# A change to a kernel

A Trainium2 kernel in raw Bass. Each change is traced through the code before it is run; then its result is given, and at the end why.

## The inputs

The reference program's inputs, by name, type and shape:

~~~text
dense_ctx: float32 [512, 16]
ids: int32 [512, 39]
tbl_0: float32 [125000, 16]
tbl_1: float32 [125000, 16]
tbl_2: float32 [125000, 16]
tbl_3: float32 [12500, 16]
tbl_4: float32 [12500, 16]
tbl_5: float32 [12500, 16]
tbl_6: float32 [125000, 16]
tbl_7: float32 [12500, 16]
tbl_8: float32 [125000, 16]
tbl_9: float32 [12500, 16]
tbl_10: float32 [1250, 16]
tbl_11: float32 [12500, 16]
tbl_12: float32 [125000, 16]
tbl_13: float32 [1000, 16]
tbl_14: float32 [12500, 16]
tbl_15: float32 [125000, 16]
tbl_16: float32 [12500, 16]
tbl_17: float32 [125000, 16]
tbl_18: float32 [125000, 16]
tbl_19: float32 [125000, 16]
tbl_20: float32 [125000, 16]
tbl_21: float32 [125000, 16]
tbl_22: float32 [125000, 16]
tbl_23: float32 [125000, 16]
tbl_24: float32 [1250, 16]
tbl_25: float32 [1000, 16]
tbl_26: float32 [1250, 16]
tbl_27: float32 [1000, 16]
tbl_28: float32 [1000, 16]
tbl_29: float32 [12500, 16]
tbl_30: float32 [12500, 16]
tbl_31: float32 [1000, 16]
tbl_32: float32 [1000, 16]
tbl_33: float32 [1000, 16]
tbl_34: float32 [1250, 16]
tbl_35: float32 [1000, 16]
tbl_36: float32 [1000, 16]
tbl_37: float32 [1000, 16]
tbl_38: float32 [12500, 16]
W_top1: float32 [400, 512]
b_top1: float32 [512]
W_top2: float32 [512, 256]
b_top2: float32 [256]
W_top3: float32 [256, 1]
L0_rec_W0: float32 [128, 1521]
L0_rec_b0: float32 [128]
L0_rec_W1: float32 [128, 4992]
L0_rec_b1: float32 [128]
L0_rec_W2: float32 [128, 4992]
L0_rec_b2: float32 [128]
~~~

## The kernel

This version passes the check below.

~~~python
from contextlib import ExitStack
import concourse.bass as bass
from concourse import mybir
B, F, D, H = 512, 39, 16, 128
P = 128
COLS = 512
TILES_PER_GROUP = COLS // P
GROUPS = B * D // COLS
TILES = GROUPS * TILES_PER_GROUP
GB = COLS // D
TB = P // D
QUARTERS = B // P
FD = F * D
J1 = F + 1
SHIFTS = F // 2 + 1
PER_BLOCK = P // F
BLOCKS = -(-SHIFTS // PER_BLOCK)
ROWS = [F * min(PER_BLOCK, SHIFTS - PER_BLOCK * b) for b in range(BLOCKS)]
PAIRS = PER_BLOCK * F
STACK = 2 * F
UNITS = COLS // H
CHUNKS = -(-F // UNITS)
WIDTH = [min(UNITS, F - UNITS * c) for c in range(CHUNKS)]
T_BANKS = 5
ACT_CHUNKS = [0, 1, 3, 5, 7, 9]
DVE_CHUNKS = [c for c in range(CHUNKS) if c not in ACT_CHUNKS]
NA, ND = len(ACT_CHUNKS), len(DVE_CHUNKS)
RED = 4
HR = H // RED
X0_COPIES = 3
W2_SLOT = 3
W2_LOADS = -(-F // W2_SLOT)
W2_SLOTS = 3
SMALL_LOADS = 8
TOP_LOADS = 6
PIECES = [(0, 3), (3, 4)]
FOLD = 8
TOP1, TOP2 = 512, 256
M1, M2 = TOP1 // P, TOP2 // P
SEL_AT = [5 + 4 * b for b in range(BLOCKS)]
PAIR_AT = [p + 4 for p in SEL_AT]
AHEAD = 15
GATHERS = (3, 2, 2, 3)
STORE_AT = 10
G_AT = 5
G_COPY_AT = 7
BIAS_AT = 5
X1_LO_AT = 37
Z0_AT = 39
SUM_AT = (1, 3, 5, 7)
def tower_program(nc, ids, tables, dense_t, pair_a, pair_b, w1, w2, b0, b1, b2,
                  top1, top_b1, top2, top_b2, top3, select, consts, out):
    f32, f32r, i32 = mybir.dt.float32, mybir.dt.float32r, mybir.dt.int32
    ALU = mybir.AluOpType
    ACT = mybir.ActivationFunctionType
    AX = mybir.AxisListType
    ctx = ExitStack()
    with ctx:
        def sb(name, shape, dt=f32):
            return ctx.enter_context(nc.sbuf_tensor(name, shape, dt))
        def pb(name, shape):
            return ctx.enter_context(nc.psum_tensor(name, shape, f32))
        def sem(name):
            return ctx.enter_context(nc.semaphore(name))
        idx = sb("idx", [P, QUARTERS * F], i32)
        emb = sb("emb", [P, 2, FD])
        emb_dram = nc.dram_tensor("emb_scratch", (B, FD), f32, kind="Internal").ap()
        rep = sb("rep", [PAIRS, COLS])
        stack = sb("stack", [STACK, COLS], f32r)
        x0t = sb("x0t", [P, TILES_PER_GROUP, J1])
        diag = sb("diag", [P, 2, TB, J1])
        pairs = sb("pairs", [PAIRS, 2, COLS])
        x1 = sb("x1", [P, COLS])
        x1_hi = sb("x1_hi", [P, COLS], f32r)
        x1_lo = sb("x1_lo", [P, COLS], f32r)
        prod = sb("prod", [P, 2, J1, H])
        x2 = sb("x2", [P, 2, H])
        G = sb("G", [P, J1, B])
        w1_hi = sb("w1_hi", [P, F * H], f32r)
        w1_lo = sb("w1_lo", [P, F * H], f32r)
        w2_ring = sb("w2_ring", [P, W2_SLOTS, W2_SLOT * H])
        w_pair = sb("w_pair", [PAIRS, BLOCKS * H])
        sel = sb("sel", [STACK, BLOCKS * PAIRS + J1], f32r)
        mask_low = sb("mask_low", [P, TB + 1])
        mask = mask_low[:, 0:TB]
        low_rows = mask_low[0:STACK, TB:TB + 1]
        z0 = sb("z0", [P, B])
        bias = sb("bias", [P, 2 + M1 + M2])
        bias16 = sb("bias16", [P, 1])
        w3 = sb("w3", [P, M2])
        flat_g = G[:, :, :].rearrange("p j b -> p (j b)")
        w1_raw = flat_g[:, 0:F * H]
        at = F * H
        pair_a_raw = flat_g[0:PAIRS, at:at + BLOCKS * H]
        at += BLOCKS * H
        pair_b_raw = flat_g[0:PAIRS, at:at + BLOCKS * H]
        at += BLOCKS * H
        sel_raw = flat_g[0:STACK, at:at + BLOCKS * PAIRS + J1]
        flat_p = prod[:, :, :, :].rearrange("p a j h -> p (a j h)")
        wt1 = flat_p[:, 0:4 * TOP1].rearrange("p (c n) -> p c n", c=4)
        wt2 = flat_p[:, 4 * TOP1:4 * TOP1 + M1 * TOP2].rearrange("p (c n) -> p c n", c=M1)
        at = 4 * TOP1 + M1 * TOP2
        h1 = flat_p[:, at:at + M1 * B].rearrange("p (c n) -> p c n", c=M1)
        at += M1 * B
        h2 = flat_p[:, at:at + M2 * B].rearrange("p (c n) -> p c n", c=M2)
        at += M2 * B
        z2 = flat_p[:, at:at + B]
        dense = flat_p[0:D, at + B:at + 2 * B]
        y = flat_p[0:1, at + 2 * B:at + 3 * B]
        t_bank = [pb(f"t_bank{i}", [P, COLS]) for i in range(T_BANKS)]
        sel_bank = pb("sel_bank", [P, COLS])
        x1_bank = pb("x1_bank", [P, COLS])
        small_bank = pb("small_bank", [P, COLS])
        g_psum = small_bank[:, 0:TB * J1].rearrange("p (b j) -> p b j", b=TB)
        x0t_psum = t_bank[(CHUNKS - 1) % T_BANKS][:, WIDTH[-1] * H:WIDTH[-1] * H + J1]
        ids_loaded = sem("ids_loaded")
        w_loaded = sem("w_loaded")
        small_loaded = sem("small_loaded")
        ones_set = sem("ones_set")
        bias16_ready = sem("bias16_ready")
        gathered = [sem(f"gathered{q}") for q in range(QUARTERS)]
        emb_stored = [sem(f"emb_stored{q}") for q in range(QUARTERS)]
        w_split_hi = sem("w_split_hi")
        w_split_lo = sem("w_split_lo")
        sel_ready = sem("sel_ready")
        w_pair_ready = sem("w_pair_ready")
        x0_loaded = sem("x0_loaded")
        stack_hi = sem("stack_hi")
        stack_lo = sem("stack_lo")
        x0t_mm = sem("x0t_mm")
        x0t_ready = sem("x0t_ready")
        sel_mm = sem("sel_mm")
        pair_ready = sem("pair_ready")
        pair_mm = sem("pair_mm")
        x1_ready = sem("x1_ready")
        x1_hi_ready = sem("x1_hi_ready")
        x1_lo_ready = sem("x1_lo_ready")
        z0_ready = sem("z0_ready")
        t_mm = sem("t_mm")
        act_scaled = sem("act_scaled")
        dve_scaled = sem("dve_scaled")
        summed = sem("summed")
        folded = sem("folded")
        diag_ready = sem("diag_ready")
        g_mm = sem("g_mm")
        g_copied = sem("g_copied")
        w2_loaded = [sem(f"w2_loaded{i}") for i in range(W2_SLOTS)]
        w2_used = sem("w2_used")
        z2_ready = sem("z2_ready")
        top_loaded = sem("top_loaded")
        top_mm = sem("top_mm")
        h_ready = sem("h_ready")
        y_ready = sem("y_ready")
        y_stored = sem("y_stored")
        block = ctx.enter_context(nc.Block())
        def scaled_before(t, c):
            tile, chunk = (t, c - T_BANKS) if c >= T_BANKS else (t - 1, c - T_BANKS + CHUNKS)
            if chunk in ACT_CHUNKS:
                return act_scaled, tile * NA + (ACT_CHUNKS.index(chunk) + 1)
            return dve_scaled, tile * ND + (DVE_CHUNKS.index(chunk) + 1)
        @block.sync
        def _(sp):
            sp.dma_start(idx[:, :].rearrange("p (q f) -> p q f", q=QUARTERS),
                         ids.rearrange("(q p) f -> p q f", p=P)).then_inc(ids_loaded, 16)
            sp.dma_start(sel_raw, select).then_inc(w_loaded, 16)
            sp.dma_start(pair_a_raw, pair_a).then_inc(w_loaded, 16)
            sp.dma_start(pair_b_raw, pair_b).then_inc(w_loaded, 16)
            sp.dma_start(w1_raw, w1).then_inc(w_loaded, 16)
            for slot in range(2):
                sp.dma_start(prod[:, slot, F, :], b1.to_broadcast([P, H])).then_inc(small_loaded, 16)
            sp.dma_start(mask_low[:, :], consts).then_inc(small_loaded, 16)
            sp.dma_start(bias[:, 0:1], b0).then_inc(small_loaded, 16)
            sp.dma_start(bias[:, 1:2], b2).then_inc(small_loaded, 16)
            sp.dma_start(bias[:, 2:2 + M1], top_b1).then_inc(small_loaded, 16)
            sp.dma_start(bias[:, 2 + M1:], top_b2).then_inc(small_loaded, 16)
            sp.dma_start(w3[:, :], top3).then_inc(small_loaded, 16)
            for i in range(W2_SLOTS):
                sp.dma_start(w2_ring[:, i, :], w2[:, i * W2_SLOT * H:(i + 1) * W2_SLOT * H]).then_inc(w2_loaded[i], 16)
            def load_x0(g):
                src = emb_dram[bass.ds(g * GB, GB), :].rearrange("b (f d) -> f b d", d=D)
                for row in range(0, PAIRS, F):
                    sp.dma_start(rep[row:row + F, :].rearrange("f (b d) -> f b d", d=D), src).then_inc(x0_loaded, 16)
            for q in range(QUARTERS):
                sp.wait_ge(emb_stored[q], 16)
                if q == 0:
                    load_x0(0)
                with sp.Fori(max(q * GROUPS // QUARTERS, 1), (q + 1) * GROUPS // QUARTERS) as g:
                    sp.wait_ge(pair_ready, g * BLOCKS)
                    sp.wait_ge(stack_lo, g)
                    load_x0(g)
            sp.wait_ge(summed, TILES * RED)
            for c in range(3):
                sp.dma_start(wt1[:, c, :], top1[c * P:(c + 1) * P, :]).then_inc(top_loaded, 16)
            sp.dma_start(wt1[0:D, 3, :], top1[3 * P:3 * P + D, :]).then_inc(top_loaded, 16)
            sp.dma_start(dense, dense_t).then_inc(top_loaded, 16)
            sp.dma_start(wt2, top2.rearrange("(c p) n -> p c n", p=P)).then_inc(top_loaded, 16)
            for i in range(W2_SLOTS, W2_LOADS):
                n = min(W2_SLOT, F - i * W2_SLOT)
                sp.wait_ge(w2_used, i - W2_SLOTS + 1)
                sp.dma_start(w2_ring[:, i % W2_SLOTS, 0:n * H],
                             w2[:, i * W2_SLOT * H:(i * W2_SLOT + n) * H]).then_inc(w2_loaded[i % W2_SLOTS], 16)
            sp.wait_ge(y_ready, 1)
            sp.dma_start(out.rearrange("b o -> o b"), y).then_inc(y_stored, 16)
            sp.wait_ge(y_stored, 16)
        @block.gpsimd
        def _(pool):
            pool.memset(x0t[:, :, :], 1.0).then_inc(ones_set, 1)
            pool.wait_ge(ids_loaded, 16)
            def gather(q, f):
                if q >= 2 and f == 0:
                    pool.wait_ge(emb_stored[q - 2], 16)
                pool.indirect_dma_start(
                    out=emb[:, q % 2, f * D:(f + 1) * D], out_offset=None, in_=tables[f],
                    in_offset=bass.IndirectOffsetOnAxis(ap=idx[:, q * F + f:q * F + f + 1], axis=0),
                ).then_inc(gathered[q], 16)
            def store(q):
                pool.wait_ge(gathered[q], 16 * F)
                pool.dma_start(emb_dram[q * P:(q + 1) * P, :], emb[:, q % 2, :]).then_inc(emb_stored[q], 16)
            def diagonal(t, slot, first):
                pool.wait_ge(x0t_ready, t + 1)
                if not first:
                    pool.wait_ge(g_mm, t - 1)
                pool.tensor_tensor(
                    diag[:, slot % 2, :, :],
                    x0t[:, slot:slot + 1, :].to_broadcast([P, TB, J1]),
                    mask.unsqueeze(2).to_broadcast([P, TB, J1]), ALU.mult).then_inc(diag_ready, 1)
            def fold(t, slot):
                ends = 2 * FOLD // UNITS
                pool.wait_ge(act_scaled, t * NA + sum(c < ends for c in ACT_CHUNKS))
                pool.wait_ge(dve_scaled, t * ND + sum(c < ends for c in DVE_CHUNKS))
                pool.tensor_tensor(prod[:, slot % 2, FOLD:2 * FOLD, :], prod[:, slot % 2, FOLD:2 * FOLD, :],
                                   prod[:, slot % 2, 0:FOLD, :], ALU.add).then_inc(folded, 1)
            for f in range(F):
                gather(0, f)
            store(0)
            pool.wait_ge(small_loaded, 16 * SMALL_LOADS)
            left = [(q, f) for q in range(1, QUARTERS) for f in range(F)]
            def gather_some(n):
                for q, f in left[:n]:
                    gather(q, f)
                del left[:n]
            gather_some(AHEAD)
            def group(g, first=False, gathers=False):
                for s in range(TILES_PER_GROUP):
                    t = g * TILES_PER_GROUP + s
                    fold(t, s)
                    diagonal(t, s, first and s < 2)
                    if gathers:
                        gather_some(GATHERS[s])
                        if t % (TILES // QUARTERS) == STORE_AT:
                            store(1 + t // (TILES // QUARTERS))
            for g in range(GROUPS - GROUPS // QUARTERS):
                group(g, first=g == 0, gathers=True)
            with pool.Fori(GROUPS - GROUPS // QUARTERS, GROUPS) as g:
                group(g)
        @block.tensor
        def _(pe):
            def select_pairs(g, b):
                if b == 0:
                    pe.wait_ge(stack_lo, g + 1)
                if not (b == 0 and isinstance(g, int) and g == 0):
                    pe.wait_ge(pair_ready, g * BLOCKS + b)
                pe.matmul(sel_bank[0:ROWS[b], :], sel[:, b * PAIRS:b * PAIRS + ROWS[b]], stack[:, :],
                          start=True, stop=True).then_inc(sel_mm, 1)
            def pair_product(g, b):
                pe.wait_ge(pair_ready, g * BLOCKS + (b + 1))
                if b == 0 and not (isinstance(g, int) and g == 0):
                    pe.wait_ge(x1_ready, g)
                pe.matmul(x1_bank[:, :], w_pair[0:ROWS[b], b * H:(b + 1) * H], pairs[0:ROWS[b], b % 2, :],
                          start=b == 0, stop=b == BLOCKS - 1).then_inc(pair_mm, 1)
            def transpose_x0(s):
                pe.matmul(x0t_psum, stack[:, s * P:(s + 1) * P], sel[:, BLOCKS * PAIRS:],
                          start=True, stop=True).then_inc(x0t_mm, 1)
            def g_product(t, slot):
                pe.wait_ge(summed, (t + 1) * RED)
                pe.wait_ge(diag_ready, t + 1)
                if not (isinstance(t, int) and t == 0):
                    pe.wait_ge(g_copied, t)
                pe.matmul(small_bank[:, 0:TB * J1], x2[:, slot % 2, :],
                          diag[:, slot % 2, :, :].rearrange("p b j -> p (b j)"),
                          start=True, stop=True).then_inc(g_mm, 1)
            def t_chunk(t, s, c, first_tile, last):
                if not (first_tile and c < T_BANKS):
                    pe.wait_ge(*scaled_before(t, c))
                if c == CHUNKS - 1 - T_BANKS:
                    pe.wait_ge(x0t_ready, TILES if last else t + TILES_PER_GROUP)
                if c == CHUNKS - 1 and not last:
                    transpose_x0(s)
                cols = slice(c * COLS, c * COLS + WIDTH[c] * H)
                acc = t_bank[c % T_BANKS][:, 0:WIDTH[c] * H]
                hi, lo = x1_hi[:, s * P:(s + 1) * P], x1_lo[:, s * P:(s + 1) * P]
                pe.matmul(acc, hi, w1_hi[:, cols], start=True, stop=False)
                pe.matmul(acc, hi, w1_lo[:, cols], start=False, stop=False)
                pe.matmul(acc, lo, w1_hi[:, cols], start=False, stop=True).then_inc(t_mm, 1)
            def group(g, first=False, last=False):
                for s in range(TILES_PER_GROUP):
                    t = g * TILES_PER_GROUP + s
                    pe.wait_ge(x1_lo_ready, g * len(PIECES) + (1 if s < 3 else 2))
                    for c in range(CHUNKS):
                        p = s * CHUNKS + c
                        t_chunk(t, s, c, first and s == 0, last)
                        if c == G_AT and not (first and s < 2):
                            g_product(t - 2, s)
                        if not last:
                            if p in SEL_AT:
                                select_pairs(g + 1, SEL_AT.index(p))
                            if p in PAIR_AT:
                                pair_product(g + 1, PAIR_AT.index(p))
            pe.wait_ge(sel_ready, 1)
            pe.wait_ge(w_pair_ready, 1)
            for b in range(BLOCKS):
                select_pairs(0, b)
                if b < TILES_PER_GROUP:
                    if b > 0:
                        pe.wait_ge(x0t_ready, b)
                    transpose_x0(b)
                if b > 0:
                    pair_product(0, b - 1)
            pair_product(0, BLOCKS - 1)
            pe.wait_ge(w_split_lo, 1)
            group(0, first=True)
            with pe.Fori(1, GROUPS - 1) as g:
                group(g)
            group(GROUPS - 1, last=True)
            g_product(TILES - 2, 0)
            g_product(TILES - 1, 1)
            pe.wait_ge(g_copied, TILES)
            for j in range(F):
                i, k = j // W2_SLOT, j % W2_SLOT
                if k == 0:
                    pe.wait_ge(w2_loaded[i % W2_SLOTS], 16 * (i // W2_SLOTS + 1))
                mm = pe.matmul(t_bank[0][:, :], w2_ring[:, i % W2_SLOTS, k * H:(k + 1) * H], G[:, j, :],
                               start=j == 0, stop=j == F - 1)
                if k == W2_SLOT - 1 or j == F - 1:
                    mm.then_inc(w2_used, 1)
            pe.wait_ge(top_loaded, 16 * TOP_LOADS)
            pe.wait_ge(z0_ready, GROUPS)
            feats = [z0[:, :], G[:, F, :], dense, z2]
            weights = [(0, P), (1, P), (3, D), (2, P)]
            for m in range(M1):
                for n in range(3):
                    w, k = weights[n]
                    pe.matmul(t_bank[1 + m][:, :], wt1[0:k, w, m * P:(m + 1) * P], feats[n],
                              start=n == 0, stop=False)
            pe.wait_ge(z2_ready, 1)
            for m in range(M1):
                pe.matmul(t_bank[1 + m][:, :], wt1[:, 2, m * P:(m + 1) * P], feats[3],
                          start=False, stop=True).then_inc(top_mm, 1)
            for m in range(M2):
                for c in range(M1):
                    pe.wait_ge(h_ready, c + 1)
                    mm = pe.matmul((sel_bank, x1_bank)[m][:, :], wt2[:, c, m * P:(m + 1) * P], h1[:, c, :],
                                   start=c == 0, stop=c == M1 - 1)
                mm.then_inc(top_mm, 1)
            for m in range(M2):
                pe.wait_ge(h_ready, M1 + m + 1)
                mm = pe.matmul(small_bank[0:1, :], w3[:, m:m + 1], h2[:, m, :], start=m == 0, stop=m == M2 - 1)
            mm.then_inc(top_mm, 1)
        @block.scalar
        def _(act):
            def copy_x0t(g, s, first):
                t = g * TILES_PER_GROUP + s
                act.wait_ge(x0t_mm, t + 1)
                if not first:
                    prev = t - TILES_PER_GROUP
                    act.wait_ge(act_scaled, (prev + 1) * NA)
                    act.wait_ge(dve_scaled, (prev + 1) * ND)
                    act.wait_ge(diag_ready, prev + 1)
                act.activation(x0t[:, s, 0:F], x0t_psum[:, 0:F], ACT.Copy).then_inc(x0t_ready, 1)
            def split_x0_hi(g, first):
                act.wait_ge(x0_loaded, (g + 1) * (16 * X0_COPIES))
                if not first:
                    act.wait_ge(x0t_mm, g * TILES_PER_GROUP)
                    act.wait_ge(sel_mm, g * BLOCKS)
                act.activation(stack[:, :], rep[0:STACK, :], ACT.Copy).then_inc(stack_hi, 1)
            def bias_x1(g, first):
                act.wait_ge(pair_mm, (g + 1) * BLOCKS)
                if not first:
                    act.wait_ge(x1_lo_ready, g * len(PIECES))
                    act.wait_ge(z0_ready, g)
                act.activation(x1[:, :], x1_bank[:, :], ACT.Identity, bias=bias[:, 0:1]).then_inc(x1_ready, 1)
            def split_x1_hi(g, i, first):
                a, b = PIECES[i]
                act.wait_ge(x1_ready, g + 1)
                if not first:
                    act.wait_ge(t_mm, (g - 1) * (TILES_PER_GROUP * CHUNKS) + b * CHUNKS)
                act.activation(x1_hi[:, a * P:b * P], x1[:, a * P:b * P], ACT.Copy).then_inc(x1_hi_ready, 1)
            def copy_g(t, g, s):
                act.wait_ge(g_mm, t + 1)
                act.activation(G[:, :, bass.ds(g * GB + s * TB, TB)].rearrange("p j b -> p b j"),
                               g_psum, ACT.Copy).then_inc(g_copied, 1)
            def scale_chunk(t, s, c, first):
                act.wait_ge(t_mm, t * CHUNKS + (c + 1))
                if c == ACT_CHUNKS[0]:
                    act.wait_ge(x0t_ready, t + 1)
                    if not (first and s < 2):
                        act.wait_ge(summed, (t - 1) * RED)
                for u in range(WIDTH[c]):
                    j = c * UNITS + u
                    last = act.activation(prod[:, s % 2, j, :], t_bank[c % T_BANKS][:, u * H:(u + 1) * H],
                                          ACT.Copy, scale=x0t[:, s, j:j + 1])
                last.then_inc(act_scaled, 1)
            def group(g, first=False, last=False):
                for s in range(TILES_PER_GROUP):
                    t = g * TILES_PER_GROUP + s
                    for c in ACT_CHUNKS:
                        scale_chunk(t, s, c, first)
                        if s == 0 and c == 1:
                            split_x1_hi(g, 1, first)
                        if c == 0:
                            if s > 0 and not last:
                                copy_x0t(g + 1, s - 1, False)
                            if s == 0 and not first:
                                copy_x0t(g, TILES_PER_GROUP - 1, False)
                        if c == G_COPY_AT and not (first and s < 2):
                            copy_g(t - 2, g if s >= 2 else g - 1, (s - 2) % TILES_PER_GROUP)
                        if not last:
                            if s == 0 and c == 1:
                                split_x0_hi(g + 1, False)
                            if s == 3 and c == BIAS_AT:
                                bias_x1(g + 1, False)
                                split_x1_hi(g + 1, 0, False)
            act.wait_ge(w_loaded, 16 * 4)
            act.activation(sel[:, :], sel_raw, ACT.Copy).then_inc(sel_ready, 1)
            act.activation(w1_hi[:, :], w1_raw, ACT.Copy).then_inc(w_split_hi, 1)
            act.wait_ge(ones_set, 1)
            act.wait_ge(small_loaded, 16 * SMALL_LOADS)
            split_x0_hi(0, True)
            for s in range(TILES_PER_GROUP):
                copy_x0t(0, s, True)
            bias_x1(0, True)
            split_x1_hi(0, 0, True)
            group(0, first=True)
            with act.Fori(1, GROUPS - 1) as g:
                group(g)
            group(GROUPS - 1, last=True)
            copy_g(TILES - 2, GROUPS - 1, 2)
            copy_g(TILES - 1, GROUPS - 1, 3)
            act.wait_ge(bias16_ready, 1)
            act.wait_ge(w2_used, W2_LOADS)
            act.activation(z2, t_bank[0][:, :], ACT.Identity, bias=bias16[:, 0:1]).then_inc(z2_ready, 1)
            for m in range(M1):
                act.wait_ge(top_mm, m + 1)
                act.activation(h1[:, m, :], t_bank[1 + m][:, :], ACT.Relu, bias=bias[:, 2 + m:3 + m]).then_inc(h_ready, 1)
            for m in range(M2):
                act.wait_ge(top_mm, M1 + m + 1)
                act.activation(h2[:, m, :], (sel_bank, x1_bank)[m][:, :], ACT.Relu,
                               bias=bias[:, 2 + M1 + m:3 + M1 + m]).then_inc(h_ready, 1)
            act.wait_ge(top_mm, M1 + M2 + 1)
            act.activation(y, small_bank[0:1, :], ACT.Copy).then_inc(y_ready, 1)
        @block.vector
        def _(dve):
            def split_x0_lo(g):
                dve.wait_ge(stack_hi, g + 1)
                dve.scalar_tensor_tensor(out=stack[:, :], in0=rep[0:STACK, :], scalar=low_rows, in1=stack[:, :],
                                         op0=ALU.mult, op1=ALU.subtract).then_inc(stack_lo, 1)
            def form_pairs(g, b, first):
                dve.wait_ge(sel_mm, g * BLOCKS + (b + 1))
                if not (first and b < 2):
                    dve.wait_ge(pair_mm, g * BLOCKS + max(b - 1, 0))
                dve.tensor_tensor(pairs[0:ROWS[b], b % 2, :], sel_bank[0:ROWS[b], :], rep[0:ROWS[b], :],
                                  ALU.mult).then_inc(pair_ready, 1)
            def split_x1_lo(g, i):
                a, b = PIECES[i]
                dve.wait_ge(x1_hi_ready, g * len(PIECES) + (i + 1))
                dve.tensor_tensor(x1_lo[:, a * P:b * P], x1[:, a * P:b * P], x1_hi[:, a * P:b * P],
                                  ALU.subtract).then_inc(x1_lo_ready, 1)
            def sum_z0(g):
                dve.wait_ge(x1_ready, g + 1)
                dve.tensor_reduce(z0[:, bass.ds(g * GB, GB)],
                                  x1[:, :].rearrange("p (b d) -> p b d", d=D), AX.X, ALU.add)\
                   .then_inc(z0_ready, 1)
            def scale_chunk(t, s, c, first):
                dve.wait_ge(t_mm, t * CHUNKS + (c + 1))
                if c == DVE_CHUNKS[0]:
                    dve.wait_ge(x0t_ready, t + 1)
                    if not (first and s < 2):
                        dve.wait_ge(summed, (t - 1) * RED)
                j, n = c * UNITS, WIDTH[c]
                dve.tensor_tensor(prod[:, s % 2, j:j + n, :],
                                  t_bank[c % T_BANKS][:, 0:n * H].rearrange("p (j h) -> p j h", h=H),
                                  x0t[:, s, j:j + n].unsqueeze(2).to_broadcast([P, n, H]),
                                  ALU.mult).then_inc(dve_scaled, 1)
            def sum_over_j(t, slot, i, first):
                if i == 0:
                    dve.wait_ge(act_scaled, (t + 1) * NA)
                    dve.wait_ge(dve_scaled, (t + 1) * ND)
                    dve.wait_ge(folded, t + 1)
                    if not first:
                        dve.wait_ge(g_mm, t - 1)
                h = slice(i * HR, (i + 1) * HR)
                dve.tensor_reduce(x2[:, slot % 2, h], prod[:, slot % 2, FOLD:, h].rearrange("p j h -> p h j"),
                                  AX.X, ALU.add).then_inc(summed, 1)
            def group(g, first=False, last=False):
                for s in range(TILES_PER_GROUP):
                    t = g * TILES_PER_GROUP + s
                    for c in range(CHUNKS):
                        p = s * CHUNKS + c
                        if c in DVE_CHUNKS:
                            scale_chunk(t, s, c, first)
                        if not last:
                            if p in SEL_AT:
                                form_pairs(g + 1, SEL_AT.index(p), False)
                            if p == 2:
                                split_x0_lo(g + 1)
                            if p == X1_LO_AT:
                                split_x1_lo(g + 1, 0)
                            if p == Z0_AT:
                                sum_z0(g + 1)
                        if p == 2:
                            split_x1_lo(g, 1)
                        if c in SUM_AT and not (first and s == 0):
                            sum_over_j(t - 1, s + 1, SUM_AT.index(c), first and s < 3)
            dve.wait_ge(w_loaded, 16 * 4)
            dve.tensor_tensor(w_pair[:, :], pair_a_raw, pair_b_raw, ALU.add).then_inc(w_pair_ready, 1)
            dve.wait_ge(w_split_hi, 1)
            dve.tensor_tensor(w1_lo[:, :], w1_raw, w1_hi[:, :], ALU.subtract).then_inc(w_split_lo, 1)
            dve.wait_ge(small_loaded, 16 * SMALL_LOADS)
            dve.tensor_scalar(bias16[:, :], bias[:, 1:2], float(D), None, ALU.mult).then_inc(bias16_ready, 1)
            split_x0_lo(0)
            for b in range(BLOCKS):
                form_pairs(0, b, True)
            split_x1_lo(0, 0)
            sum_z0(0)
            group(0, first=True)
            with dve.Fori(1, GROUPS - 1) as g:
                group(g)
            group(GROUPS - 1, last=True)
            for i in range(RED):
                sum_over_j(TILES - 1, 1, i, False)
def kernel(**inputs):
    import numpy as np
    import concourse.bacc as _bacc
    from concourse.bass_utils import run_bass_kernel_spmd as _run
    w0 = np.asarray(inputs["L0_rec_W0"]).reshape(H, F, F)
    zero = np.zeros((F, H), w0.dtype)
    def shifted(w, first):
        wide = np.concatenate([w, w], axis=1).reshape(F * 2 * F, H)
        rows = [wide[s:s + (F - 1) * (2 * F + 1) + 1:2 * F + 1] for s in range(SHIFTS)]
        if not first:
            rows[0] = zero
        rows += [zero] * (BLOCKS * PER_BLOCK - SHIFTS)
        return np.ascontiguousarray(np.stack(rows).reshape(BLOCKS, PAIRS, H).transpose(1, 0, 2)).reshape(PAIRS, BLOCKS * H)
    def by_k(w):
        return np.ascontiguousarray(np.asarray(w).reshape(H, F, H).transpose(2, 1, 0)).reshape(H, F * H)
    select = np.zeros((STACK, BLOCKS * PAIRS + J1), np.float32)
    for row, sign in ((0, -1.0), (F, 1.0)):
        for s in range(SHIFTS):
            for j in range(F):
                select[row + (j + s) % F, s * F + j] = sign
        for j in range(F):
            select[row + j, BLOCKS * PAIRS + j] = sign
    masks = np.zeros((P, TB + 1), np.float32)
    for p in range(P):
        masks[p, p // D] = 1.0
        masks[p, TB] = float(p >= F)
    arrays = {
        "ids": np.ascontiguousarray(inputs["ids"]),
        "dense_t": np.ascontiguousarray(np.asarray(inputs["dense_ctx"]).T),
        "pair_a": shifted(w0.transpose(1, 2, 0), True),
        "pair_b": shifted(w0.transpose(2, 1, 0), False),
        "w1": by_k(inputs["L0_rec_W1"]),
        "w2": by_k(inputs["L0_rec_W2"]),
        "b0": np.asarray(inputs["L0_rec_b0"]).reshape(H, 1),
        "b1": np.asarray(inputs["L0_rec_b1"]).reshape(1, H),
        "b2": np.asarray(inputs["L0_rec_b2"]).reshape(H, 1),
        "top1": np.ascontiguousarray(inputs["W_top1"]),
        "top_b1": np.ascontiguousarray(np.asarray(inputs["b_top1"]).reshape(M1, P).T),
        "top2": np.ascontiguousarray(inputs["W_top2"]),
        "top_b2": np.ascontiguousarray(np.asarray(inputs["b_top2"]).reshape(M2, P).T),
        "top3": np.ascontiguousarray(np.asarray(inputs["W_top3"]).reshape(M2, P).T),
        "select": select,
        "consts": masks,
    }
    for f in range(F):
        arrays[f"tbl_{f}"] = np.ascontiguousarray(inputs[f"tbl_{f}"])
    nc = _bacc.Bacc("TRN2", target_bir_lowering=False, num_devices=1)
    aps = {n: nc.dram_tensor(f"in_{n}", a.shape, mybir.dt.from_np(a.dtype), kind="ExternalInput").ap()
           for n, a in arrays.items()}
    out = nc.dram_tensor("out_y", (B, 1), mybir.dt.float32, kind="ExternalOutput").ap()
    tables = [aps.pop(f"tbl_{f}") for f in range(F)]
    tower_program(nc, tables=tables, out=out, **aps)
    r = _run(nc, [{f"in_{n}": a for n, a in arrays.items()}], core_ids=[0])
    return r.results[0]["out_y"]
~~~

## The check

Each version is built for the chip and then run in the instruction-level simulator with its race detector on. The run must end, and the outputs must be finite and agree with the reference within bounds. A version can fail by a data race, a semaphore race, a deadlock, NaN or inf, wrong values, a read of memory that it has not written, or a refusal by the build. The simulator fills memory that was never written with NaN and refuses most reads of bytes that still belong to an earlier tile.

## Change 1, to the kernel above

~~~diff
--- before.py
+++ after.py
@@ -17,7 +17,6 @@
 BLOCKS = -(-SHIFTS // PER_BLOCK)
 ROWS = [F * min(PER_BLOCK, SHIFTS - PER_BLOCK * b) for b in range(BLOCKS)]
 PAIRS = PER_BLOCK * F
-STACK = 2 * F
 UNITS = COLS // H
 CHUNKS = -(-F // UNITS)
 WIDTH = [min(UNITS, F - UNITS * c) for c in range(CHUNKS)]
@@ -31,14 +30,15 @@
 W2_SLOT = 3
 W2_LOADS = -(-F // W2_SLOT)
 W2_SLOTS = 3
-SMALL_LOADS = 8
+SMALL_LOADS = 9
 TOP_LOADS = 6
 PIECES = [(0, 3), (3, 4)]
 FOLD = 8
 TOP1, TOP2 = 512, 256
 M1, M2 = TOP1 // P, TOP2 // P
-SEL_AT = [5 + 4 * b for b in range(BLOCKS)]
-PAIR_AT = [p + 4 for p in SEL_AT]
+FORM_AT = [3 + 4 * b for b in range(BLOCKS)]
+PAIR_AT = [p + 3 for p in FORM_AT]
+X0T_AT = 6
 AHEAD = 15
 GATHERS = (3, 2, 2, 3)
 STORE_AT = 10
@@ -46,10 +46,12 @@
 G_COPY_AT = 7
 BIAS_AT = 5
 X1_LO_AT = 37
-Z0_AT = 39
+X1_LO_LAST_AT = 2
+HALVINGS = 3
+Z0_TILE = 1
 SUM_AT = (1, 3, 5, 7)
 def tower_program(nc, ids, tables, dense_t, pair_a, pair_b, w1, w2, b0, b1, b2,
-                  top1, top_b1, top2, top_b2, top3, select, consts, out):
+                  top1, top_b1, top2, top_b2, top3, identity, sample_mask, out):
     f32, f32r, i32 = mybir.dt.float32, mybir.dt.float32r, mybir.dt.int32
     ALU = mybir.AluOpType
     ACT = mybir.ActivationFunctionType
@@ -66,7 +68,7 @@
         emb = sb("emb", [P, 2, FD])
         emb_dram = nc.dram_tensor("emb_scratch", (B, FD), f32, kind="Internal").ap()
         rep = sb("rep", [PAIRS, COLS])
-        stack = sb("stack", [STACK, COLS], f32r)
+        shift = sb("shift", [PAIRS, 2, COLS])
         x0t = sb("x0t", [P, TILES_PER_GROUP, J1])
         diag = sb("diag", [P, 2, TB, J1])
         pairs = sb("pairs", [PAIRS, 2, COLS])
@@ -80,10 +82,8 @@
         w1_lo = sb("w1_lo", [P, F * H], f32r)
         w2_ring = sb("w2_ring", [P, W2_SLOTS, W2_SLOT * H])
         w_pair = sb("w_pair", [PAIRS, BLOCKS * H])
-        sel = sb("sel", [STACK, BLOCKS * PAIRS + J1], f32r)
-        mask_low = sb("mask_low", [P, TB + 1])
-        mask = mask_low[:, 0:TB]
-        low_rows = mask_low[0:STACK, TB:TB + 1]
+        ident = sb("ident", [F, F])
+        mask = sb("mask", [P, TB])
         z0 = sb("z0", [P, B])
         bias = sb("bias", [P, 2 + M1 + M2])
         bias16 = sb("bias16", [P, 1])
@@ -94,8 +94,6 @@
         pair_a_raw = flat_g[0:PAIRS, at:at + BLOCKS * H]
         at += BLOCKS * H
         pair_b_raw = flat_g[0:PAIRS, at:at + BLOCKS * H]
-        at += BLOCKS * H
-        sel_raw = flat_g[0:STACK, at:at + BLOCKS * PAIRS + J1]
         flat_p = prod[:, :, :, :].rearrange("p a j h -> p (a j h)")
         wt1 = flat_p[:, 0:4 * TOP1].rearrange("p (c n) -> p c n", c=4)
         wt2 = flat_p[:, 4 * TOP1:4 * TOP1 + M1 * TOP2].rearrange("p (c n) -> p c n", c=M1)
@@ -108,11 +106,11 @@
         dense = flat_p[0:D, at + B:at + 2 * B]
         y = flat_p[0:1, at + 2 * B:at + 3 * B]
         t_bank = [pb(f"t_bank{i}", [P, COLS]) for i in range(T_BANKS)]
-        sel_bank = pb("sel_bank", [P, COLS])
+        x0t_bank = pb("x0t_bank", [P, COLS])
         x1_bank = pb("x1_bank", [P, COLS])
         small_bank = pb("small_bank", [P, COLS])
         g_psum = small_bank[:, 0:TB * J1].rearrange("p (b j) -> p b j", b=TB)
-        x0t_psum = t_bank[(CHUNKS - 1) % T_BANKS][:, WIDTH[-1] * H:WIDTH[-1] * H + J1]
+        x0t_psum = x0t_bank[:, 0:TILES_PER_GROUP * F].rearrange("p (s f) -> p s f", f=F)
         ids_loaded = sem("ids_loaded")
         w_loaded = sem("w_loaded")
         small_loaded = sem("small_loaded")
@@ -122,19 +120,17 @@
         emb_stored = [sem(f"emb_stored{q}") for q in range(QUARTERS)]
         w_split_hi = sem("w_split_hi")
         w_split_lo = sem("w_split_lo")
-        sel_ready = sem("sel_ready")
         w_pair_ready = sem("w_pair_ready")
         x0_loaded = sem("x0_loaded")
-        stack_hi = sem("stack_hi")
-        stack_lo = sem("stack_lo")
+        shifted = [sem(f"shifted{i}") for i in range(2)]
         x0t_mm = sem("x0t_mm")
         x0t_ready = sem("x0t_ready")
-        sel_mm = sem("sel_mm")
         pair_ready = sem("pair_ready")
         pair_mm = sem("pair_mm")
         x1_ready = sem("x1_ready")
         x1_hi_ready = sem("x1_hi_ready")
         x1_lo_ready = sem("x1_lo_ready")
+        halved = sem("halved")
         z0_ready = sem("z0_ready")
         t_mm = sem("t_mm")
         act_scaled = sem("act_scaled")
@@ -158,17 +154,20 @@
             if chunk in ACT_CHUNKS:
                 return act_scaled, tile * NA + (ACT_CHUNKS.index(chunk) + 1)
             return dve_scaled, tile * ND + (DVE_CHUNKS.index(chunk) + 1)
+        def slot_shifts(b):
+            return sum(ROWS[i] // F for i in range(b % 2, b + 1, 2))
+        PER_SLOT = [slot_shifts(BLOCKS - 1 - (BLOCKS - 1 + i) % 2) for i in range(2)]
         @block.sync
         def _(sp):
             sp.dma_start(idx[:, :].rearrange("p (q f) -> p q f", q=QUARTERS),
                          ids.rearrange("(q p) f -> p q f", p=P)).then_inc(ids_loaded, 16)
-            sp.dma_start(sel_raw, select).then_inc(w_loaded, 16)
             sp.dma_start(pair_a_raw, pair_a).then_inc(w_loaded, 16)
             sp.dma_start(pair_b_raw, pair_b).then_inc(w_loaded, 16)
             sp.dma_start(w1_raw, w1).then_inc(w_loaded, 16)
             for slot in range(2):
                 sp.dma_start(prod[:, slot, F, :], b1.to_broadcast([P, H])).then_inc(small_loaded, 16)
-            sp.dma_start(mask_low[:, :], consts).then_inc(small_loaded, 16)
+            sp.dma_start(mask[:, :], sample_mask).then_inc(small_loaded, 16)
+            sp.dma_start(ident[:, :], identity).then_inc(small_loaded, 16)
             sp.dma_start(bias[:, 0:1], b0).then_inc(small_loaded, 16)
             sp.dma_start(bias[:, 1:2], b2).then_inc(small_loaded, 16)
             sp.dma_start(bias[:, 2:2 + M1], top_b1).then_inc(small_loaded, 16)
@@ -180,14 +179,24 @@
                 src = emb_dram[bass.ds(g * GB, GB), :].rearrange("b (f d) -> f b d", d=D)
                 for row in range(0, PAIRS, F):
                     sp.dma_start(rep[row:row + F, :].rearrange("f (b d) -> f b d", d=D), src).then_inc(x0_loaded, 16)
+            def shift_x0(g, first):
+                sp.wait_ge(x0_loaded, (g + 1) * (16 * X0_COPIES))
+                for b in range(BLOCKS):
+                    if not (first and b < 2):
+                        sp.wait_ge(pair_ready, g * BLOCKS + max(b - 1, 0))
+                    for i in range(ROWS[b] // F):
+                        s = b * PER_BLOCK + i
+                        sp.dma_start(shift[i * F:(i + 1) * F, b % 2, :], rep[s:s + F, :]).then_inc(shifted[b % 2], 16)
             for q in range(QUARTERS):
                 sp.wait_ge(emb_stored[q], 16)
                 if q == 0:
                     load_x0(0)
+                    shift_x0(0, True)
                 with sp.Fori(max(q * GROUPS // QUARTERS, 1), (q + 1) * GROUPS // QUARTERS) as g:
                     sp.wait_ge(pair_ready, g * BLOCKS)
-                    sp.wait_ge(stack_lo, g)
+                    sp.wait_ge(x0t_mm, g)
                     load_x0(g)
+                    shift_x0(g, False)
             sp.wait_ge(summed, TILES * RED)
             for c in range(3):
                 sp.dma_start(wt1[:, c, :], top1[c * P:(c + 1) * P, :]).then_inc(top_loaded, 16)
@@ -223,13 +232,23 @@
                 pool.tensor_tensor(
                     diag[:, slot % 2, :, :],
                     x0t[:, slot:slot + 1, :].to_broadcast([P, TB, J1]),
-                    mask.unsqueeze(2).to_broadcast([P, TB, J1]), ALU.mult).then_inc(diag_ready, 1)
+                    mask[:, :].unsqueeze(2).to_broadcast([P, TB, J1]), ALU.mult).then_inc(diag_ready, 1)
             def fold(t, slot):
                 ends = 2 * FOLD // UNITS
                 pool.wait_ge(act_scaled, t * NA + sum(c < ends for c in ACT_CHUNKS))
                 pool.wait_ge(dve_scaled, t * ND + sum(c < ends for c in DVE_CHUNKS))
                 pool.tensor_tensor(prod[:, slot % 2, FOLD:2 * FOLD, :], prod[:, slot % 2, FOLD:2 * FOLD, :],
                                    prod[:, slot % 2, 0:FOLD, :], ALU.add).then_inc(folded, 1)
+            def sum_z0(g):
+                pool.wait_ge(x1_lo_ready, (g + 1) * len(PIECES))
+                by_d = x1[:, :].rearrange("p (b d) -> p b d", d=D)
+                n, halvings = D // 2, 0
+                while n > 1:
+                    pool.tensor_tensor(by_d[:, :, 0:n], by_d[:, :, 0:n], by_d[:, :, n:2 * n], ALU.add).then_inc(halved, 1)
+                    n, halvings = n // 2, halvings + 1
+                    pool.wait_ge(halved, g * HALVINGS + halvings)
+                pool.tensor_tensor(z0[:, bass.ds(g * GB, GB)].unsqueeze(2), by_d[:, :, 0:1], by_d[:, :, 1:2],
+                                   ALU.add).then_inc(z0_ready, 1)
             for f in range(F):
                 gather(0, f)
             store(0)
@@ -245,6 +264,8 @@
                     t = g * TILES_PER_GROUP + s
                     fold(t, s)
                     diagonal(t, s, first and s < 2)
+                    if s == Z0_TILE:
+                        sum_z0(g)
                     if gathers:
                         gather_some(GATHERS[s])
                         if t % (TILES // QUARTERS) == STORE_AT:
@@ -255,22 +276,20 @@
                 group(g)
         @block.tensor
         def _(pe):
-            def select_pairs(g, b):
-                if b == 0:
-                    pe.wait_ge(stack_lo, g + 1)
-                if not (b == 0 and isinstance(g, int) and g == 0):
-                    pe.wait_ge(pair_ready, g * BLOCKS + b)
-                pe.matmul(sel_bank[0:ROWS[b], :], sel[:, b * PAIRS:b * PAIRS + ROWS[b]], stack[:, :],
-                          start=True, stop=True).then_inc(sel_mm, 1)
             def pair_product(g, b):
                 pe.wait_ge(pair_ready, g * BLOCKS + (b + 1))
                 if b == 0 and not (isinstance(g, int) and g == 0):
                     pe.wait_ge(x1_ready, g)
                 pe.matmul(x1_bank[:, :], w_pair[0:ROWS[b], b * H:(b + 1) * H], pairs[0:ROWS[b], b % 2, :],
                           start=b == 0, stop=b == BLOCKS - 1).then_inc(pair_mm, 1)
-            def transpose_x0(s):
-                pe.matmul(x0t_psum, stack[:, s * P:(s + 1) * P], sel[:, BLOCKS * PAIRS:],
-                          start=True, stop=True).then_inc(x0t_mm, 1)
+            def transpose_x0(g, first):
+                pe.wait_ge(x0_loaded, (g + 1) * (16 * X0_COPIES))
+                if not first:
+                    pe.wait_ge(x0t_ready, g * TILES_PER_GROUP)
+                for s in range(TILES_PER_GROUP):
+                    mm = pe.matmul(x0t_psum[:, s, :], rep[0:F, s * P:(s + 1) * P], ident[:, :],
+                                   start=True, stop=True)
+                mm.then_inc(x0t_mm, 1)
             def g_product(t, slot):
                 pe.wait_ge(summed, (t + 1) * RED)
                 pe.wait_ge(diag_ready, t + 1)
@@ -279,13 +298,9 @@
                 pe.matmul(small_bank[:, 0:TB * J1], x2[:, slot % 2, :],
                           diag[:, slot % 2, :, :].rearrange("p b j -> p (b j)"),
                           start=True, stop=True).then_inc(g_mm, 1)
-            def t_chunk(t, s, c, first_tile, last):
+            def t_chunk(t, s, c, first_tile):
                 if not (first_tile and c < T_BANKS):
                     pe.wait_ge(*scaled_before(t, c))
-                if c == CHUNKS - 1 - T_BANKS:
-                    pe.wait_ge(x0t_ready, TILES if last else t + TILES_PER_GROUP)
-                if c == CHUNKS - 1 and not last:
-                    transpose_x0(s)
                 cols = slice(c * COLS, c * COLS + WIDTH[c] * H)
                 acc = t_bank[c % T_BANKS][:, 0:WIDTH[c] * H]
                 hi, lo = x1_hi[:, s * P:(s + 1) * P], x1_lo[:, s * P:(s + 1) * P]
@@ -298,25 +313,19 @@
                     pe.wait_ge(x1_lo_ready, g * len(PIECES) + (1 if s < 3 else 2))
                     for c in range(CHUNKS):
                         p = s * CHUNKS + c
-                        t_chunk(t, s, c, first and s == 0, last)
+                        t_chunk(t, s, c, first and s == 0)
                         if c == G_AT and not (first and s < 2):
                             g_product(t - 2, s)
                         if not last:
-                            if p in SEL_AT:
-                                select_pairs(g + 1, SEL_AT.index(p))
+                            if p == X0T_AT:
+                                transpose_x0(g + 1, False)
                             if p in PAIR_AT:
                                 pair_product(g + 1, PAIR_AT.index(p))
-            pe.wait_ge(sel_ready, 1)
+            pe.wait_ge(small_loaded, 16 * SMALL_LOADS)
+            transpose_x0(0, True)
             pe.wait_ge(w_pair_ready, 1)
             for b in range(BLOCKS):
-                select_pairs(0, b)
-                if b < TILES_PER_GROUP:
-                    if b > 0:
-                        pe.wait_ge(x0t_ready, b)
-                    transpose_x0(b)
-                if b > 0:
-                    pair_product(0, b - 1)
-            pair_product(0, BLOCKS - 1)
+                pair_product(0, b)
             pe.wait_ge(w_split_lo, 1)
             group(0, first=True)
             with pe.Fori(1, GROUPS - 1) as g:
@@ -349,7 +358,7 @@
             for m in range(M2):
                 for c in range(M1):
                     pe.wait_ge(h_ready, c + 1)
-                    mm = pe.matmul((sel_bank, x1_bank)[m][:, :], wt2[:, c, m * P:(m + 1) * P], h1[:, c, :],
+                    mm = pe.matmul((x0t_bank, x1_bank)[m][:, :], wt2[:, c, m * P:(m + 1) * P], h1[:, c, :],
                                    start=c == 0, stop=c == M1 - 1)
                 mm.then_inc(top_mm, 1)
             for m in range(M2):
@@ -360,19 +369,13 @@
         def _(act):
             def copy_x0t(g, s, first):
                 t = g * TILES_PER_GROUP + s
-                act.wait_ge(x0t_mm, t + 1)
+                act.wait_ge(x0t_mm, g + 1)
                 if not first:
                     prev = t - TILES_PER_GROUP
                     act.wait_ge(act_scaled, (prev + 1) * NA)
                     act.wait_ge(dve_scaled, (prev + 1) * ND)
                     act.wait_ge(diag_ready, prev + 1)
-                act.activation(x0t[:, s, 0:F], x0t_psum[:, 0:F], ACT.Copy).then_inc(x0t_ready, 1)
-            def split_x0_hi(g, first):
-                act.wait_ge(x0_loaded, (g + 1) * (16 * X0_COPIES))
-                if not first:
-                    act.wait_ge(x0t_mm, g * TILES_PER_GROUP)
-                    act.wait_ge(sel_mm, g * BLOCKS)
-                act.activation(stack[:, :], rep[0:STACK, :], ACT.Copy).then_inc(stack_hi, 1)
+                act.activation(x0t[:, s, 0:F], x0t_psum[:, s, :], ACT.Copy).then_inc(x0t_ready, 1)
             def bias_x1(g, first):
                 act.wait_ge(pair_mm, (g + 1) * BLOCKS)
                 if not first:
@@ -405,7 +408,7 @@
                     t = g * TILES_PER_GROUP + s
                     for c in ACT_CHUNKS:
                         scale_chunk(t, s, c, first)
-                        if s == 0 and c == 1:
+                        if s == 0 and c == ACT_CHUNKS[1]:
                             split_x1_hi(g, 1, first)
                         if c == 0:
                             if s > 0 and not last:
@@ -415,17 +418,13 @@
                         if c == G_COPY_AT and not (first and s < 2):
                             copy_g(t - 2, g if s >= 2 else g - 1, (s - 2) % TILES_PER_GROUP)
                         if not last:
-                            if s == 0 and c == 1:
-                                split_x0_hi(g + 1, False)
                             if s == 3 and c == BIAS_AT:
                                 bias_x1(g + 1, False)
                                 split_x1_hi(g + 1, 0, False)
-            act.wait_ge(w_loaded, 16 * 4)
-            act.activation(sel[:, :], sel_raw, ACT.Copy).then_inc(sel_ready, 1)
+            act.wait_ge(w_loaded, 16 * 3)
             act.activation(w1_hi[:, :], w1_raw, ACT.Copy).then_inc(w_split_hi, 1)
             act.wait_ge(ones_set, 1)
             act.wait_ge(small_loaded, 16 * SMALL_LOADS)
-            split_x0_hi(0, True)
             for s in range(TILES_PER_GROUP):
                 copy_x0t(0, s, True)
             bias_x1(0, True)
@@ -444,32 +443,23 @@
                 act.activation(h1[:, m, :], t_bank[1 + m][:, :], ACT.Relu, bias=bias[:, 2 + m:3 + m]).then_inc(h_ready, 1)
             for m in range(M2):
                 act.wait_ge(top_mm, M1 + m + 1)
-                act.activation(h2[:, m, :], (sel_bank, x1_bank)[m][:, :], ACT.Relu,
+                act.activation(h2[:, m, :], (x0t_bank, x1_bank)[m][:, :], ACT.Relu,
                                bias=bias[:, 2 + M1 + m:3 + M1 + m]).then_inc(h_ready, 1)
             act.wait_ge(top_mm, M1 + M2 + 1)
             act.activation(y, small_bank[0:1, :], ACT.Copy).then_inc(y_ready, 1)
         @block.vector
         def _(dve):
-            def split_x0_lo(g):
-                dve.wait_ge(stack_hi, g + 1)
-                dve.scalar_tensor_tensor(out=stack[:, :], in0=rep[0:STACK, :], scalar=low_rows, in1=stack[:, :],
-                                         op0=ALU.mult, op1=ALU.subtract).then_inc(stack_lo, 1)
             def form_pairs(g, b, first):
-                dve.wait_ge(sel_mm, g * BLOCKS + (b + 1))
+                dve.wait_ge(shifted[b % 2], g * (16 * PER_SLOT[b % 2]) + 16 * slot_shifts(b))
                 if not (first and b < 2):
                     dve.wait_ge(pair_mm, g * BLOCKS + max(b - 1, 0))
-                dve.tensor_tensor(pairs[0:ROWS[b], b % 2, :], sel_bank[0:ROWS[b], :], rep[0:ROWS[b], :],
+                dve.tensor_tensor(pairs[0:ROWS[b], b % 2, :], shift[0:ROWS[b], b % 2, :], rep[0:ROWS[b], :],
                                   ALU.mult).then_inc(pair_ready, 1)
             def split_x1_lo(g, i):
                 a, b = PIECES[i]
                 dve.wait_ge(x1_hi_ready, g * len(PIECES) + (i + 1))
                 dve.tensor_tensor(x1_lo[:, a * P:b * P], x1[:, a * P:b * P], x1_hi[:, a * P:b * P],
                                   ALU.subtract).then_inc(x1_lo_ready, 1)
-            def sum_z0(g):
-                dve.wait_ge(x1_ready, g + 1)
-                dve.tensor_reduce(z0[:, bass.ds(g * GB, GB)],
-                                  x1[:, :].rearrange("p (b d) -> p b d", d=D), AX.X, ALU.add)\
-                   .then_inc(z0_ready, 1)
             def scale_chunk(t, s, c, first):
                 dve.wait_ge(t_mm, t * CHUNKS + (c + 1))
                 if c == DVE_CHUNKS[0]:
@@ -499,29 +489,23 @@
                         if c in DVE_CHUNKS:
                             scale_chunk(t, s, c, first)
                         if not last:
-                            if p in SEL_AT:
-                                form_pairs(g + 1, SEL_AT.index(p), False)
-                            if p == 2:
-                                split_x0_lo(g + 1)
+                            if p in FORM_AT:
+                                form_pairs(g + 1, FORM_AT.index(p), False)
                             if p == X1_LO_AT:
                                 split_x1_lo(g + 1, 0)
-                            if p == Z0_AT:
-                                sum_z0(g + 1)
-                        if p == 2:
+                        if p == X1_LO_LAST_AT:
                             split_x1_lo(g, 1)
                         if c in SUM_AT and not (first and s == 0):
                             sum_over_j(t - 1, s + 1, SUM_AT.index(c), first and s < 3)
-            dve.wait_ge(w_loaded, 16 * 4)
+            dve.wait_ge(w_loaded, 16 * 3)
             dve.tensor_tensor(w_pair[:, :], pair_a_raw, pair_b_raw, ALU.add).then_inc(w_pair_ready, 1)
             dve.wait_ge(w_split_hi, 1)
             dve.tensor_tensor(w1_lo[:, :], w1_raw, w1_hi[:, :], ALU.subtract).then_inc(w_split_lo, 1)
             dve.wait_ge(small_loaded, 16 * SMALL_LOADS)
             dve.tensor_scalar(bias16[:, :], bias[:, 1:2], float(D), None, ALU.mult).then_inc(bias16_ready, 1)
-            split_x0_lo(0)
             for b in range(BLOCKS):
                 form_pairs(0, b, True)
             split_x1_lo(0, 0)
-            sum_z0(0)
             group(0, first=True)
             with dve.Fori(1, GROUPS - 1) as g:
                 group(g)
@@ -543,17 +527,7 @@
         return np.ascontiguousarray(np.stack(rows).reshape(BLOCKS, PAIRS, H).transpose(1, 0, 2)).reshape(PAIRS, BLOCKS * H)
     def by_k(w):
         return np.ascontiguousarray(np.asarray(w).reshape(H, F, H).transpose(2, 1, 0)).reshape(H, F * H)
-    select = np.zeros((STACK, BLOCKS * PAIRS + J1), np.float32)
-    for row, sign in ((0, -1.0), (F, 1.0)):
-        for s in range(SHIFTS):
-            for j in range(F):
-                select[row + (j + s) % F, s * F + j] = sign
-        for j in range(F):
-            select[row + j, BLOCKS * PAIRS + j] = sign
-    masks = np.zeros((P, TB + 1), np.float32)
-    for p in range(P):
-        masks[p, p // D] = 1.0
-        masks[p, TB] = float(p >= F)
+    sample_mask = np.repeat(np.eye(TB, dtype=np.float32), D, axis=0)
     arrays = {
         "ids": np.ascontiguousarray(inputs["ids"]),
         "dense_t": np.ascontiguousarray(np.asarray(inputs["dense_ctx"]).T),
@@ -569,8 +543,8 @@
         "top2": np.ascontiguousarray(inputs["W_top2"]),
         "top_b2": np.ascontiguousarray(np.asarray(inputs["b_top2"]).reshape(M2, P).T),
         "top3": np.ascontiguousarray(np.asarray(inputs["W_top3"]).reshape(M2, P).T),
-        "select": select,
-        "consts": masks,
+        "identity": np.eye(F, dtype=np.float32),
+        "sample_mask": sample_mask,
     }
     for f in range(F):
         arrays[f"tbl_{f}"] = np.ascontiguousarray(inputs[f"tbl_{f}"])
~~~

### Trace

1. The diff, in order.
- Constants: `STACK` goes, `SMALL_LOADS` 9, `FORM_AT` 3,7,…,27, `PAIR_AT` 6,10,…,30, `X0T_AT` 6, `HALVINGS` 3, `Z0_TILE` 1.
- Buffers: `stack`, `sel`, `mask_low`, `sel_raw` go; `shift`, `ident`, `mask` come. `sel_bank` becomes `x0t_bank`, and `x0t_psum` moves into it as [P,4,39].
- Semaphores: `sel_ready`, `stack_hi`, `stack_lo`, `sel_mm` go; `shifted[2]`, `halved` come.
- SP: `shift_x0`, new waits before `load_x0`.
- Pool: `sum_z0`, halving `x1` in place.
- PE: `transpose_x0` per group, no `select_pairs`.
- ACT: `copy_x0t` wait changes, `split_x0_hi` goes, `w_loaded` 16*3.
- DVE: `form_pairs` reads `shift`; `split_x0_lo`, `sum_z0` go.
- Host: `identity`, `sample_mask`.

2. Numbers: GROUPS 16, TILES 64, BLOCKS 7, ROWS six of 117 then 78, CHUNKS 10, DVE_CHUNKS 2,4,6,8. `small_loaded`: two b1, mask, ident, b0, b2, top_b1, top_b2, w3, nine in all. `w_loaded`: pair_a, pair_b, w1, three in all. SBUF per partition: +4096 (`shift`) +156 +32 against -2048 -3436 -36, so it shrinks. PSUM stays 5+3 = 8 banks. No removed name remains in use; host keys match the parameters, and `np.repeat(eye(8),16)` puts a one at column p//16.

3. Does `shift` hold the right rows? `shift[i*F:(i+1)*F, b % 2, :]` takes `rep[s:s+F, :]`, s at most 19, so row 57 is the highest read of 117. Row j is x0[(j+s)%39], which is what `select` produced. Block 6 writes and reads 78 rows. The values hold.

4. Are the `shifted` counts right? Slot 0 has blocks 0,2,4,6: 3+3+3+2 = 11; slot 1 has 9. `PER_SLOT` evaluates `slot_shifts(6)` = 11 and `slot_shifts(5)` = 9. For g=1, b=0, DVE waits 176+48 = 224; for g=15, b=6, 15*176+176. The Trainium skill warns that DMAs sharing one semaphore can mix partial counts. Could block b+2 fill block b's count? Its DMAs wait `pair_ready >= g*7+b+1`, which comes after block b was formed, hence after its full count. Only one block's DMAs per slot are in flight, and the wait is for their whole sum. Closed.

5. Overwriting of `shift` and `rep`. Block b waits `max(b-1,0)` pairs of its group, so block b-2 has been read; blocks 0 and 1 wait all of the previous group. `load_x0(g)` waits `pair_ready >= g*7`, which implies all DVE reads of `rep` and, through `shifted`, all shift DMAs' reads. It also waits `x0t_mm >= g`; the increment sits on the last of four matmuls, and the Trainium skill states that matmuls complete in program order. DVE's `rep` read follows the load through SP's `x0_loaded` wait, the DMA and `shifted`. The removed `stack_lo` wait guarded a reader that is gone.

6. Can PE and SP lock? In group g, PE at p=6 waits `x0_loaded` for g+1. That load needs `x0t_mm >= g+1`, from p=6 of the previous group (or prologue), and pairs of group g, formed in group g-1. DVE forms block b at p=4b+3; PE consumes it at 4b+6; DVE's own wait is for `pair_mm` of block b-2, issued at 4b-2. The t_bank lag of five chunks does not close a cycle: PE at chunk p needs chunk p-5 scaled, and DVE reaches 4b+3 after chunk 4b+2 at most. In group 3, `load_x0(4)` needs `emb_stored[1]`, stored by Pool at tile 10, before PE's tile 12; by then 15+27 = 42 gathers were issued against 39 needed. No cycle.

7. `x0t_bank`: four matmuls with start=True write disjoint columns 39s..39s+38. Does a later start destroy an earlier slice? The Trainium skill states that the flag clears bits, not data, and none of these accumulates. Operands `rep[0:39, 128 cols]` and `ident[39,39]` are both f32, output [128,39]. ACT reads after `x0t_mm >= g+1`; PE rewrites after `x0t_ready >= 4g`. For g=1 that is 4, from the prologue; for later g the fourth copy occurs at s=0, c=0 of the running group, before ACT needs chunk 1. PE and ACT are never in the bank together.

8. `x0t` overwrite: `copy_x0t(g+1, s-1)` waits both scale counts and `diag_ready` of tile prev. Diagonal prev needs `g_mm >= prev-1`, from PE's tile prev at c=5, while ACT stands in tile prev+1. Column 39 keeps the memset ones. Without the shared bank, `t_chunk` needs only `scaled_before`; the lost `x0t_ready` wait served the old location.

9. The in-place `x1` looks dangerous: who still reads it? `split_x1_hi` and `split_x1_lo`, both pieces. Pool waits `x1_lo_ready >= 2(g+1)`, whose last increment follows `x1_hi_ready` of both pieces, so both engines are done. The halvings run n=8,4,2, three, matching `HALVINGS`; each is followed by `wait_ge(halved, 3g+k)`, and the last adds columns 0 and 1 into z0[P,32,1]. Shapes agree, and the operands are SBUF, legal for Pool.

10. Who overwrites `x1` next? `bias_x1(g+1)` waits `z0_ready >= g+1`, at s=3, c=5; Pool does `sum_z0(g)` at tile s=1. Pool's wait needs DVE p=2 of the same group and ACT chunk 1, neither depending on that Pool step. `sum_z0` runs in all 16 groups, Fori included, so `z0_ready` reaches 16 for PE's final wait.

11. Prologue: PE waits ident (144) and `x0_loaded` 48, then pair products. DVE's `form_pairs(0,b)` waits 48 per slot, then `pair_mm` b-1; SP's third block waits one pair. ACT splits w1 before waiting on anything of PE, so DVE's `w_split_hi` wait is met. `x0t_bank` reuse by the top layer follows `g_copied` = 64, after every ACT copy of x0t. `G`'s raw region is read before PE passes `w_pair_ready` and `w_split_lo`, ahead of any `copy_g`.

12. Nothing found. The riskiest new access is Pool's in-place halving of `x1`, closed in front by `pool.wait_ge(x1_lo_ready, (g + 1) * len(PIECES))` and behind by `act.wait_ge(z0_ready, g)`. Next are the shared `shifted` semaphores, closed by SP's `pair_ready` waits. The forecast is a pass.

Verdict before the run: it passes the check (chance of passing: 89 in 100).

### Result

The version passed the check.

## Why change 1 passed

A near version failed with a data race:

~~~text
RaceCondition: Single-core race (core 0)
READ(x1) without proper synchronization with prior op WRITE(x1) which is Pool instruction #69, but this READ is only synchronized with Pool instructions through #63.
Prior Instruction I-568 :  PL TensorTensor wait:S[x1_lo_ready]>=2 out=[dt.float32@x1_set:[[512, 128], [16, 32], [1, 8]]] in=[dt.float32@x1_set:[[512, 128], [16, 32], [1, 8]], dt.float32@x1_set+8:[[512, 128], [16, 32], [1, 8]]] op=AluOpType.add 
Current Instruction I-569 :  PL TensorTensor out=[dt.float32@x1_set:[[512, 128], [16, 32], [1, 4]]] in=[dt.float32@x1_set:[[512, 128], [16, 32], [1, 4]], dt.float32@x1_set+4:[[512, 128], [16, 32], [1, 4]]] op=AluOpType.add 
~~~

From that version to this one:

~~~diff
--- before.py
+++ after.py
@@ -37,5 +37,5 @@
 TOP1, TOP2 = 512, 256
 M1, M2 = TOP1 // P, TOP2 // P
-FORM_AT = [4 + 4 * b for b in range(BLOCKS)]
+FORM_AT = [3 + 4 * b for b in range(BLOCKS)]
 PAIR_AT = [p + 3 for p in FORM_AT]
 X0T_AT = 6
@@ -47,4 +47,6 @@
 BIAS_AT = 5
 X1_LO_AT = 37
+X1_LO_LAST_AT = 2
+HALVINGS = 3
 Z0_TILE = 1
 SUM_AT = (1, 3, 5, 7)
@@ -129,4 +131,5 @@
         x1_hi_ready = sem("x1_hi_ready")
         x1_lo_ready = sem("x1_lo_ready")
+        halved = sem("halved")
         z0_ready = sem("z0_ready")
         t_mm = sem("t_mm")
@@ -240,8 +243,9 @@
                 pool.wait_ge(x1_lo_ready, (g + 1) * len(PIECES))
                 by_d = x1[:, :].rearrange("p (b d) -> p b d", d=D)
-                n = D // 2
+                n, halvings = D // 2, 0
                 while n > 1:
-                    pool.tensor_tensor(by_d[:, :, 0:n], by_d[:, :, 0:n], by_d[:, :, n:2 * n], ALU.add)
-                    n //= 2
+                    pool.tensor_tensor(by_d[:, :, 0:n], by_d[:, :, 0:n], by_d[:, :, n:2 * n], ALU.add).then_inc(halved, 1)
+                    n, halvings = n // 2, halvings + 1
+                    pool.wait_ge(halved, g * HALVINGS + halvings)
                 pool.tensor_tensor(z0[:, bass.ds(g * GB, GB)].unsqueeze(2), by_d[:, :, 0:1], by_d[:, :, 1:2],
                                    ALU.add).then_inc(z0_ready, 1)
@@ -405,5 +409,5 @@
                     for c in ACT_CHUNKS:
                         scale_chunk(t, s, c, first)
-                        if s == 0 and c == 1:
+                        if s == 0 and c == ACT_CHUNKS[1]:
                             split_x1_hi(g, 1, first)
                         if c == 0:
@@ -490,5 +494,5 @@
                             if p == X1_LO_AT:
                                 split_x1_lo(g + 1, 0)
-                        if p == 2:
+                        if p == X1_LO_LAST_AT:
                             split_x1_lo(g, 1)
                         if c in SUM_AT and not (first and s == 0):
~~~

The easiest place to break is the new `sum_z0` on Pool, which halves `x1` in place. With n = 8, 4, 2 it issues three adds. Each later add, and the final add into `z0`, reads bytes that the add just before it wrote on the same engine.

The guard is `.then_inc(halved, 1)` with `pool.wait_ge(halved, g * HALVINGS + halvings)`. The thresholds are 3g+1, 3g+2 and 3g+3: 1, 2, 3 in group 0 and 46, 47, 48 in group 15. Only these adds increment `halved`, so each value means that the previous add has completed.

The near version had the same adds without increment or wait. Its message names that pair: I-568 writes eight columns per sample, and I-569 reads columns 0 to 7 with nothing ordering the read after Pool #69.

The deciding rule comes from the message: Pool program order does not count as synchronization. The Trainium skill's GPSIMD page likewise says consecutive Pool instructions are no barrier, although its stated case is a different core's partitions.

Around the sequence, `pool.wait_ge(x1_lo_ready, (g + 1) * len(PIECES))` puts both split readers first, and `act.wait_ge(z0_ready, g)` holds back the next write of `x1`. The `FORM_AT` move was not run on its own.

On a chip. No chip run of this version is shown, and a pass in the simulator leaves that open.

The trace in hindsight. The forecast was right. Step 9 decided it: it noticed that each halving is followed by a `halved` wait and counted three of them, matching `HALVINGS`.

Step 12 credits only the waits in front of and behind the sequence, whereas the near version failed between the adds.

Step 11 is false in "waits 48 per slot": that holds for blocks 0 and 1 only. Blocks 2 and 3 wait 96, blocks 4 and 5 wait 144, and block 6 waits 176. Step 4 had the cumulative counts right, so the conclusion stands.

The pass settles, for the simulator, the doubts over `shifted` sharing, `x0t_bank` reuse and a lock between PE and SP.

To carry over. When a reduction moves to Pool as a chain of in-place adds, check that each add is held behind the add before it by a wait on its completion semaphore, with thresholds that continue across loop trips, or by an explicit drain; waits before and after the chain do not order its inside.
